# A change to a kernel

A Trainium2 kernel in Tile. Each change is traced through the code before it is run; then its result is given, and at the end why.

## The inputs

From the reference program:

~~~python
kernel_name = 'mk_sandwich_d1_jaxref_r4_2120cc'
_drawn_inputs = setup_inputs
def setup_inputs(seed: int=0):
    np.random.seed(seed)
    _w = jnp.asarray
    def _L0_attn_setup():
        import jax, jax.numpy as jnp
        import numpy as np
        DIM = 512
        HIDDEN = 1024
        BATCH = 4
        SEQ = 512
        key = jax.random.key(seed)
        ks = jax.random.split(key, 4)
        scale_in = 1.0 / np.sqrt(DIM)
        scale_out = 1.0 / np.sqrt(HIDDEN)
        return {'x': jax.random.normal(ks[0], (BATCH, SEQ, DIM), dtype=jnp.float32), 'W_in': jax.random.normal(ks[1], (HIDDEN, DIM), dtype=jnp.float32) * scale_in, 'b_in': jnp.zeros((HIDDEN,), dtype=jnp.float32), 'W_out': jax.random.normal(ks[2], (DIM, HIDDEN), dtype=jnp.float32) * scale_out, 'b_out': jnp.zeros((DIM,), dtype=jnp.float32), 'gamma': jnp.ones((HIDDEN,), dtype=jnp.float32), 'beta': jnp.zeros((HIDDEN,), dtype=jnp.float32)}
    _L0_attn_in = _L0_attn_setup()
    def _L0_ffn_setup():
        import jax, jax.numpy as jnp
        import numpy as np
        B, S, H, I = (1, 64, 512, 1536)
        def _quantized_matmul(x, w, scale):
            wq = w.astype(jnp.float8_e4m3fn).astype(x.dtype)
            y = jnp.einsum('bsi,io->bso', x, wq)
            return y * scale
        key = jax.random.key(seed)
        ks = jax.random.split(key, 7)
        return {'x': jax.random.normal(ks[0], (B, S, H), dtype=jnp.float32), 'gate_w': jax.random.normal(ks[1], (H, I), dtype=jnp.float32) * 0.02, 'up_w': jax.random.normal(ks[2], (H, I), dtype=jnp.float32) * 0.02, 'down_w': jax.random.normal(ks[3], (I, H), dtype=jnp.float32) * 0.02, 'gate_scale': jax.random.uniform(ks[4], (I,), dtype=jnp.float32, minval=0.5, maxval=1.5), 'up_scale': jax.random.uniform(ks[5], (I,), dtype=jnp.float32, minval=0.5, maxval=1.5), 'down_scale': jax.random.uniform(ks[6], (H,), dtype=jnp.float32, minval=0.5, maxval=1.5)}
    _L0_ffn_in = _L0_ffn_setup()
    _d = {'L0_attn_x': _L0_attn_in['x'], 'L0_attn_W_in': _L0_attn_in['W_in'], 'L0_attn_b_in': _L0_attn_in['b_in'], 'L0_attn_W_out': _L0_attn_in['W_out'], 'L0_attn_b_out': _L0_attn_in['b_out'], 'L0_attn_gamma': _L0_attn_in['gamma'], 'L0_attn_beta': _L0_attn_in['beta'], 'L0_ffn_gate_w': _L0_ffn_in['gate_w'], 'L0_ffn_up_w': _L0_ffn_in['up_w'], 'L0_ffn_down_w': _L0_ffn_in['down_w'], 'L0_ffn_gate_scale': _L0_ffn_in['gate_scale'], 'L0_ffn_up_scale': _L0_ffn_in['up_scale'], 'L0_ffn_down_scale': _L0_ffn_in['down_scale']}
    _x0 = _d['L0_attn_x']
    _d['L0_attn_x'] = jax.random.normal(jax.random.fold_in(jax.random.key(seed), 1), (2, 1024, 512), dtype=_x0.dtype)
    del _x0
    return _d
def setup_inputs(seed=0):
    import zlib
    import numpy as np
    out = dict(_drawn_inputs(seed))
    spreads = {'L0_attn_b_in': (0.0, 0.1),
     'L0_attn_b_out': (0.0, 0.1),
     'L0_attn_gamma': (1.0, 0.2),
     'L0_attn_beta': (0.0, 0.1)}
    factors = {}
    for name, (base, spread) in spreads.items():
        noise = np.random.default_rng([zlib.crc32(name.encode()), seed]).standard_normal(out[name].shape)
        drawn = base * np.exp(spread * noise) if base else spread * noise
        out[name] = jnp.asarray(drawn.astype(out[name].dtype))
    for name, factor in factors.items():
        out[name] = (out[name] * factor).astype(out[name].dtype)
    return out
~~~

## The kernel

This version passes the check below.

~~~python
from contextlib import ExitStack
import concourse.bass as bass
import concourse.tile as tile
from concourse import mybir
from concourse._compat import with_exitstack
from concourse.masks import make_identity
F32 = mybir.dt.float32
I32 = mybir.dt.int32
AF = mybir.ActivationFunctionType
ALU = mybir.AluOpType
PSUM = bass.MemoryType.PSUM
P = 128
EPS = 1e-5
EXP_MASK = 0x7F800000
HALF_BIT = 0x00400000
MAGIC_MIN = 1.5 * 2.0**14
F8_OVER = 1.58e33
@with_exitstack
def rnn_then_quantized_glu(
    ctx: ExitStack,
    tc: tile.TileContext,
    x: bass.AP,
    w_in: bass.AP,
    w_out: bass.AP,
    per_hidden: bass.AP,
    per_ffn: bass.AP,
    b_out: bass.AP,
    down_scale: bass.AP,
    gate_w: bass.AP,
    up_w: bass.AP,
    down_w: bass.AP,
    out: bass.AP,
):
    nc = tc.nc
    B, S, D = x.shape
    H = w_in.shape[1]
    I = gate_w.shape[1]
    ND, NH, NI = D // P, H // P, I // P
    T = P
    NCHUNK = S // T
    J = NH * B
    N = B * T
    const = ctx.enter_context(tc.tile_pool(name="const", bufs=1))
    weights = ctx.enter_context(tc.tile_pool(name="weights", bufs=1))
    xpool = ctx.enter_context(tc.tile_pool(name="xpool", bufs=3))
    seqp = ctx.enter_context(tc.tile_pool(name="seqp", bufs=2))
    work = ctx.enter_context(tc.tile_pool(name="work", bufs=2))
    small = ctx.enter_context(tc.tile_pool(name="small", bufs=4))
    fpool = ctx.enter_context(tc.tile_pool(name="fpool", bufs=NI + 4))
    ps_t = ctx.enter_context(tc.tile_pool(name="ps_t", bufs=1, space=PSUM))
    ps_u = ctx.enter_context(tc.tile_pool(name="ps_u", bufs=2, space=PSUM))
    ps_y = ctx.enter_context(tc.tile_pool(name="ps_y", bufs=2, space=PSUM))
    ps_g = ctx.enter_context(tc.tile_pool(name="ps_g", bufs=3, space=PSUM))
    x_tiles = {}
    def load_x(c):
        xt = xpool.tile([P, B, D], F32, tag="x", name=f"x_{c}")
        nc.sync.dma_start(out=xt, in_=x[:, c * T : (c + 1) * T, :].rearrange("b p d -> p b d"))
        x_tiles[c] = xt
    load_x(0)
    hid = const.tile([P, 3, NH], F32, name="hid")
    nc.sync.dma_start(out=hid, in_=per_hidden)
    win_sb = weights.tile([P, ND, H], F32, name="win_sb")
    for dc in range(ND):
        nc.sync.dma_start(out=win_sb[:, dc, :], in_=w_in[dc * P : (dc + 1) * P, :])
    load_x(1)
    gate_sb = weights.tile([P, ND, I], F32, name="gate_sb")
    up_sb = weights.tile([P, ND, I], F32, name="up_sb")
    down_sb = weights.tile([P, NI, D], F32, name="down_sb")
    wout_sb = weights.tile([P, NH, D], F32, name="wout_sb")
    for dst, src in ((gate_sb, gate_w), (up_sb, up_w)):
        for dc in range(ND):
            nc.sync.dma_start(out=dst[:, dc, :], in_=src[dc * P : (dc + 1) * P, :])
    for g in range(NI // 4):
        nc.sync.dma_start(
            out=down_sb[:, 4 * g : 4 * g + 4, :],
            in_=down_w[4 * g * P : (4 * g + 4) * P, :].rearrange("(c p) d -> p c d", p=P),
        )
    nc.sync.dma_start(out=wout_sb, in_=w_out.rearrange("(c p) d -> p c d", p=P))
    ffs = const.tile([P, 2, NI], F32, name="ffs")
    nc.sync.dma_start(out=ffs, in_=per_ffn)
    bout_bc = const.tile([P, D], F32, name="bout_bc")
    nc.sync.dma_start(out=bout_bc, in_=b_out.partition_broadcast(P))
    dsc_bc = const.tile([P, D], F32, name="dsc_bc")
    nc.sync.dma_start(out=dsc_bc, in_=down_scale.partition_broadcast(P))
    ident = const.tile([P, P], F32, name="ident")
    make_identity(nc, ident)
    mhalf = const.tile([P, 1], F32, name="mhalf")
    nc.vector.memset(mhalf, -0.5)
    bias_u = const.tile([P, NH], F32, name="bias_u")
    nc.vector.tensor_tensor(bias_u, hid[:, 0, :], hid[:, 1, :], ALU.add)
    coef = const.tile([P, NH, B, 2], F32, name="coef")
    nc.vector.memset(coef, 0.0)
    for b in range(B):
        nc.vector.tensor_copy(coef[:, :, b, 1], hid[:, 2, :])
    coef2 = coef.rearrange("p h b k -> p (h b k)")
    def stats(src):
        st = small.tile([P, nc.vector.BN_STATS_DIM], F32, tag="st", name="st")
        nc.vector.bn_stats(st, src)
        mv = small.tile([P, nc.vector.BN_AGGR_DIM], F32, tag="mv", name="mv", bufs=6)
        nc.vector.bn_aggr(mv, st)
        var = small.tile([P, 1], F32, tag="var", name="var")
        nc.gpsimd.tensor_scalar(var, mv[:, 1:2], EPS, None, ALU.add)
        rstd = small.tile([P, 1], F32, tag="rstd", name="rstd", bufs=6)
        nc.gpsimd.tensor_tensor(rstd, var, mhalf, ALU.pow)
        return mv, rstd
    def normed(dst, src, mv_rstd):
        mv, rstd = mv_rstd
        nc.vector.tensor_scalar(dst, src, mv[:, 0:1], rstd, ALU.subtract, ALU.mult)
    def transposed(dst, src, b):
        pt = ps_t.tile([P, ND, P], F32, tag="pt", name="pt")
        for dc in range(ND):
            nc.tensor.transpose(pt[:, dc, :], src[:, dc * P : (dc + 1) * P], ident)
        nc.scalar.copy(dst[:, :, b * P : (b + 1) * P], pt)
    def quantize_units(w):
        flat = w.rearrange("p c n -> p (c n)")
        units = []
        for s in range(0, flat.shape[1], 512):
            ws = flat[:, s : s + 512]
            def unit(ws=ws):
                m = work.tile([P, 512], F32, tag="qm", name="qm")
                t = work.tile([P, 512], F32, tag="qt", name="qt")
                nc.scalar.activation(t, ws, AF.Copy, scale=2.0**20)
                nc.vector.tensor_scalar(
                    m.bitcast(I32), t.bitcast(I32), EXP_MASK, HALF_BIT, ALU.bitwise_and, ALU.bitwise_or
                )
                nc.vector.scalar_tensor_tensor(t, m, MAGIC_MIN, ws, ALU.max, ALU.add)
                nc.vector.scalar_tensor_tensor(m, m, MAGIC_MIN, t, ALU.max, ALU.subtract)
                nc.vector.scalar_tensor_tensor(t, m, F8_OVER, m, ALU.mult, ALU.mult)
                nc.vector.scalar_tensor_tensor(ws, t, 0.0, m, ALU.mult, ALU.subtract)
            units.append(unit)
        return units
    pairs = {}
    def pre_units(c):
        xt = x_tiles[c]
        held = {}
        def first():
            held["xT"] = work.tile([P, ND, N], F32, tag="xT", name=f"xT_{c}")
            pairs[c] = seqp.tile([P, T + 1, J, 2], F32, tag="pairs", name=f"pairs_{c}")
        def stat(b):
            held["s", b] = stats(xt[:, b, :])
        def norm(b):
            held["n", b] = work.tile([P, D], F32, tag="xn", name=f"xn_{c}_{b}")
            normed(held["n", b], xt[:, b, :], held["s", b])
        def trans(b):
            transposed(held["xT"], held["n", b], b)
        def mm(hc):
            pu = held["u", hc] = ps_u.tile([P, N], F32, tag="pu", name=f"pu_{c}_{hc}")
            for dc in range(ND):
                nc.tensor.matmul(
                    pu,
                    lhsT=win_sb[:, dc, hc * P : (hc + 1) * P],
                    rhs=held["xT"][:, dc, :],
                    start=(dc == 0),
                    stop=(dc == ND - 1),
                )
        def evac(hc):
            nc.scalar.activation(
                pairs[c][:, 0:T, hc * B : (hc + 1) * B, 1].rearrange("p t b -> p b t"),
                held["u", hc].rearrange("p (b t) -> p b t", b=B),
                AF.Identity,
                bias=bias_u[:, hc : hc + 1],
            )
        def step(hc):
            if hc < NH:
                mm(hc)
            if hc >= 1:
                evac(hc - 1)
        units = [first]
        units += [lambda b=b: stat(b) for b in range(B)]
        units += [lambda b=b: norm(b) for b in range(B)]
        units += [lambda b=b: trans(b) for b in range(B)]
        units += [lambda hc=hc: step(hc) for hc in range(NH + 1)]
        return units
    def y_units(c):
        xt = x_tiles[c]
        held = {}
        def mm(b):
            py = held["p", b] = ps_y.tile([P, D], F32, tag="py", name=f"py_{c}_{b}")
            for hc in range(NH):
                nc.tensor.matmul(
                    py,
                    lhsT=pairs[c][:, 1 : T + 1, hc * B + b, 0],
                    rhs=wout_sb[:, hc, :],
                    start=(hc == 0),
                    stop=(hc == NH - 1),
                )
        def evac(b):
            y = held["y", b] = work.tile([P, D], F32, tag="y", name=f"y_{c}_{b}")
            nc.vector.tensor_tensor(y, held["p", b], bout_bc, ALU.add)
            held["s", b] = stats(y)
        def resid(b):
            y = held["y", b]
            normed(y, y, held["s", b])
            nc.vector.tensor_tensor(xt[:, b, :], xt[:, b, :], y, ALU.add)
        return (
            [lambda b=b: mm(b) for b in range(B)]
            + [lambda b=b: evac(b) for b in range(B)]
            + [lambda b=b: resid(b) for b in range(B)]
        )
    def ffn_units(c):
        x1 = x_tiles[c]
        held = {}
        def first():
            held["hT"] = work.tile([P, ND, N], F32, tag="xT", name=f"hT_{c}")
        def stat(b):
            held["s", b] = stats(x1[:, b, :])
        def norm(b):
            held["n", b] = work.tile([P, D], F32, tag="xn", name=f"h_{c}_{b}")
            normed(held["n", b], x1[:, b, :], held["s", b])
        def trans(b):
            transposed(held["hT"], held["n", b], b)
        def mm(fc):
            pg = held["g", fc] = ps_g.tile([P, 2, N], F32, tag="pg", name=f"pg_{c}_{fc}")
            for k, w in enumerate((gate_sb, up_sb)):
                for dc in range(ND):
                    nc.tensor.matmul(
                        pg[:, k, :],
                        lhsT=w[:, dc, fc * P : (fc + 1) * P],
                        rhs=held["hT"][:, dc, :],
                        start=(dc == 0),
                        stop=(dc == ND - 1),
                    )
        def evac(fc):
            pg = held["g", fc]
            g = work.tile([P, N], F32, tag="gate", name=f"gate_{c}_{fc}")
            nc.scalar.activation(g, pg[:, 0, :], AF.Silu, scale=ffs[:, 0, fc : fc + 1])
            f = held["f", fc] = fpool.tile([P, N], F32, tag="f", name=f"f_{c}_{fc}")
            nc.vector.scalar_tensor_tensor(f, pg[:, 1, :], ffs[:, 1, fc : fc + 1], g, ALU.mult, ALU.mult)
        def step(fc):
            if fc < NI:
                mm(fc)
            if fc >= 1:
                evac(fc - 1)
        def down(b):
            pd = held["d", b] = ps_y.tile([P, D], F32, tag="py", name=f"pd_{c}_{b}")
            for fc in range(NI):
                nc.tensor.matmul(
                    pd,
                    lhsT=held["f", fc][:, b * P : (b + 1) * P],
                    rhs=down_sb[:, fc, :],
                    start=(fc == 0),
                    stop=(fc == NI - 1),
                )
        def devac(b):
            o = held["o", b] = work.tile([P, D], F32, tag="o", name=f"o_{c}_{b}")
            nc.vector.tensor_tensor(o, held["d", b], dsc_bc, ALU.mult)
            held["t", b] = stats(o)
        def fin(b):
            o = held["o", b]
            normed(o, o, held["t", b])
            nc.vector.tensor_tensor(o, o, x1[:, b, :], ALU.add)
            nc.sync.dma_start(out=out[b, c * T : (c + 1) * T, :], in_=o)
        units = [first]
        for f, n in ((stat, B), (norm, B), (trans, B), (step, NI + 1), (down, B), (devac, B), (fin, B)):
            units += [lambda f=f, i=i: f(i) for i in range(n)]
        return units
    for unit in pre_units(0):
        unit()
    nc.vector.memset(pairs[0][:, 0, :, 0], 0.0)
    for c in range(NCHUNK):
        units = []
        if c == 0:
            units += quantize_units(gate_sb) + quantize_units(up_sb)
        if c >= 1:
            units += y_units(c - 1)
        if c + 1 < NCHUNK:
            units += pre_units(c + 1)
        if c == 0:
            units += quantize_units(down_sb)
        if c >= 1:
            units += ffn_units(c - 1)
        if 1 <= c and c + 2 < NCHUNK:
            units.append(lambda c=c: load_x(c + 2))
        if c == 0 and NCHUNK > 2:
            load_x(2)
        done = 0
        for t in range(T):
            z = small.tile([P, J, 2], F32, tag="z", name=f"z_{c}_{t}")
            nc.vector.tensor_tensor_scan(
                z.rearrange("p j k -> p (j k)"),
                coef2,
                pairs[c][:, t, :, :].rearrange("p j k -> p (j k)"),
                0.0,
                ALU.mult,
                ALU.add,
            )
            if t == T - 1 and c + 1 < NCHUNK:
                for unit in units[done:]:
                    unit()
                done = len(units)
                nc.scalar.activation(pairs[c + 1][:, 0, :, 0], z[:, :, 1], AF.Tanh)
            nc.scalar.activation(pairs[c][:, t + 1, :, 0], z[:, :, 1], AF.Tanh)
            upto = (t + 1) * len(units) // T
            for unit in units[done:upto]:
                unit()
            done = max(done, upto)
    for unit in y_units(NCHUNK - 1) + ffn_units(NCHUNK - 1):
        unit()
def kernel(**inputs):
    import numpy as np
    import concourse.bacc as bacc
    from concourse.bass_utils import run_bass_kernel_spmd
    a = {k[3:]: np.asarray(v) for k, v in inputs.items()}
    def columns(*names):
        return np.ascontiguousarray(np.stack([a[n].reshape(-1, P).T for n in names], axis=1))
    laid = {
        "x": np.ascontiguousarray(a["attn_x"]),
        "w_in": np.ascontiguousarray(a["attn_W_in"].T),
        "w_out": np.ascontiguousarray(a["attn_W_out"].T),
        "per_hidden": columns("attn_b_in", "attn_beta", "attn_gamma"),
        "per_ffn": columns("ffn_gate_scale", "ffn_up_scale"),
        "b_out": np.ascontiguousarray(a["attn_b_out"]),
        "down_scale": np.ascontiguousarray(a["ffn_down_scale"]),
        "gate_w": np.ascontiguousarray(a["ffn_gate_w"]),
        "up_w": np.ascontiguousarray(a["ffn_up_w"]),
        "down_w": np.ascontiguousarray(a["ffn_down_w"]),
    }
    nc = bacc.Bacc("TRN2", target_bir_lowering=False, num_devices=1)
    args = [
        nc.dram_tensor(f"in_{n}_dram", v.shape, mybir.dt.from_np(v.dtype), kind="ExternalInput").ap()
        for n, v in laid.items()
    ]
    args.append(nc.dram_tensor("out_dram", laid["x"].shape, F32, kind="ExternalOutput").ap())
    with tile.TileContext(nc) as tc:
        rnn_then_quantized_glu(tc, *args)
    r = run_bass_kernel_spmd(nc, [{f"in_{n}_dram": v for n, v in laid.items()}], core_ids=[0])
    return r.results[0]["out_dram"]
~~~

## The check

Each version is built for the chip and then run in the instruction-level simulator with its race detector on. The run must end, and the outputs must be finite and agree with the reference within bounds. A version can fail by a data race, a semaphore race, a deadlock, NaN or inf, wrong values, a read of memory that it has not written, or a refusal by the build. The simulator fills memory that was never written with NaN and refuses most reads of bytes that still belong to an earlier tile. Tile gives a tile its slot at its first write; tiles of one tag take their slots in the order in which the code first writes them, while other ready work may be reordered; a deadlock over slots is found when the kernel is built. The race detector takes semaphore waits and drains, with what follows from them, as order. Queue order serves between TensorE's matmuls and transposes, except in the row-tile case below; on another engine it does not order a compute instruction's write after an earlier compute instruction's read, whatever the distance. It also counts as data races, when nothing orders them, two engines on one PSUM bank and 32-partition quadrant, reads included; two matmuls from different row tiles of one tiling mode into one bank and quadrant; and two Pool instructions in which different Q7 cores both read or both write the same 16 partitions, the cores being counted from each operand's start partition. A wait on an engine's compute instruction covers its earlier compute instructions. Most reads of SBUF or PSUM bytes last written under another tensor's name are refused, padding included.

## Change 1, to the kernel above

~~~diff
--- before.py
+++ after.py
@@ -5,9 +5,12 @@
 from concourse._compat import with_exitstack
 from concourse.masks import make_identity
 F32 = mybir.dt.float32
+F32R = mybir.dt.float32r
+F8 = mybir.dt.float8e4
 I32 = mybir.dt.int32
 AF = mybir.ActivationFunctionType
 ALU = mybir.AluOpType
+AX = mybir.AxisListType
 PSUM = bass.MemoryType.PSUM
 P = 128
 EPS = 1e-5
@@ -15,8 +18,491 @@
 HALF_BIT = 0x00400000
 MAGIC_MIN = 1.5 * 2.0**14
 F8_OVER = 1.58e33
+G = 8
+WARM = 96
 @with_exitstack
-def rnn_then_quantized_glu(
+def segmented(
+    ctx: ExitStack,
+    tc: tile.TileContext,
+    x: bass.AP,
+    w_in: bass.AP,
+    w_out: bass.AP,
+    per_hidden: bass.AP,
+    per_ffn: bass.AP,
+    b_out: bass.AP,
+    down_scale: bass.AP,
+    gate_w: bass.AP,
+    up_w: bass.AP,
+    down_w: bass.AP,
+    out: bass.AP,
+    flag: bass.AP,
+):
+    nc = tc.nc
+    B, S, D = x.shape
+    H = w_in.shape[1]
+    I = gate_w.shape[1]
+    ND, NH, NI = D // P, H // P, I // P
+    L = S // G
+    GB = G * B
+    WB = GB - 1
+    TT = P // GB
+    K = 2 * TT
+    N = K * GB
+    NB = L // K
+    x_tok = x.rearrange("b (g s) d -> s (b g) d", g=G)
+    out_tok = out.rearrange("b (g s) d -> s (b g) d", g=G)
+    const = ctx.enter_context(tc.tile_pool(name="const", bufs=1))
+    weights = ctx.enter_context(tc.tile_pool(name="weights", bufs=1))
+    states = ctx.enter_context(tc.tile_pool(name="states", bufs=1))
+    small = ctx.enter_context(tc.tile_pool(name="small", bufs=4))
+    ps_t = ctx.enter_context(tc.tile_pool(name="ps_t", bufs=1, space=PSUM))
+    ps_y = ctx.enter_context(tc.tile_pool(name="ps_y", bufs=2, space=PSUM))
+    ps_d = ctx.enter_context(tc.tile_pool(name="ps_d", bufs=2, space=PSUM))
+    ps_g = ctx.enter_context(tc.tile_pool(name="ps_g", bufs=3, space=PSUM))
+    gate_sb = weights.tile([P, ND, I], F32R, name="gate_sb")
+    up_sb = weights.tile([P, ND, I], F32R, name="up_sb")
+    down_sb = weights.tile([P, NI, D], F32R, name="down_sb")
+    wout_sb = weights.tile([P, NH, D], F32, name="wout_sb")
+    hid = const.tile([P, 3, NH], F32, name="hid")
+    ident = const.tile([P, P], F32, name="ident")
+    mhalf = const.tile([P, 1], F32, name="mhalf")
+    bias_u = const.tile([P, NH], F32, name="bias_u")
+    coef = const.tile([P, NH, GB], F32, name="coef")
+    coefw = const.tile([P, NH, WB], F32, name="coefw")
+    ones = const.tile([P, 1], F32, name="ones")
+    ffs = const.tile([P, 2, NI], F32, name="ffs")
+    bout_bc = const.tile([P, D], F32, name="bout_bc")
+    dsc_bc = const.tile([P, D], F32, name="dsc_bc")
+    W_PIECE = 768
+    pieces = [
+        t.rearrange("p c n -> p (c n)")[:, i : i + W_PIECE]
+        for t in (gate_sb, up_sb, down_sb)
+        for i in range(0, ND * I, W_PIECE)
+    ]
+    n_sums = len(pieces)
+    sums = const.tile([P, n_sums], F32, name="sums")
+    def constants():
+        make_identity(nc, ident)
+        nc.gpsimd.memset(mhalf, -0.5)
+        nc.vector.memset(ones, 1.0)
+        nc.vector.tensor_tensor(bias_u, hid[:, 0, :], hid[:, 1, :], ALU.add)
+        nc.vector.tensor_copy(coef, hid[:, 2, :].unsqueeze(2).broadcast_to([P, NH, GB]))
+        nc.vector.tensor_copy(coefw, hid[:, 2, :].unsqueeze(2).broadcast_to([P, NH, WB]))
+    def stats(src):
+        st = small.tile([P, nc.vector.BN_STATS_DIM], F32, tag="st", name="st")
+        nc.vector.bn_stats(st, src)
+        return mean_rstd(st)
+    def mean_rstd(st):
+        mv = small.tile([P, nc.vector.BN_AGGR_DIM], F32, tag="mv", name="mv", bufs=8)
+        nc.vector.bn_aggr(mv, st)
+        var = small.tile([P, 1], F32, tag="var", name="var")
+        nc.gpsimd.tensor_scalar(var, mv[:, 1:2], EPS, 1.0, ALU.add, ALU.mult)
+        rstd = small.tile([P, 1], F32, tag="rstd", name="rstd", bufs=8)
+        nc.gpsimd.tensor_tensor(rstd, var, mhalf, ALU.pow)
+        return mv[:, 0:1], rstd
+    def transposed(pt, src):
+        for dc in range(ND):
+            nc.tensor.transpose(pt[:, dc, :], src[:, dc * P : (dc + 1) * P], ident)
+    us = {}
+    early = ExitStack()
+    win_p = early.enter_context(tc.tile_pool(name="win_p", bufs=1))
+    xp = early.enter_context(tc.tile_pool(name="xp", bufs=6))
+    xw = early.enter_context(tc.tile_pool(name="xw", bufs=2))
+    wst = early.enter_context(tc.tile_pool(name="wst", bufs=3))
+    first = NB - WARM // K
+    order = list(range(first, NB)) + list(range(first))
+    held = {}
+    win_sb = win_p.tile([P, ND, H], F32, name="win_sb")
+    def load_x(n, j, queue=nc.sync):
+        i = 2 * order[n] + j
+        held["x", n, j] = xp.tile([P, D], F32, tag="x", name=f"x_{i}")
+        queue.dma_start(out=held["x", n, j], in_=x_tok[i * TT : (i + 1) * TT])
+    def load_win(i):
+        at = slice(i * H // 4, (i + 1) * H // 4)
+        nc.sync.dma_start(out=win_sb[:, :, at], in_=w_in.rearrange("(c p) n -> p c n", p=P)[:, :, at])
+    todo = []
+    for dst, src in ((gate_sb, gate_w), (up_sb, up_w)):
+        todo += [(dst, src, a, k, I // 3) for a in range(ND) for k in range(3)]
+    todo += [(down_sb, down_w, a, 0, D) for a in range(NI)]
+    n_quant = len(todo)
+    def load_w(i):
+        dst, src, a, k, w = todo[i]
+        held["ws", i] = wst.tile([P, w], F32, tag="ws", name="ws")
+        nc.sync.dma_start(out=held["ws", i], in_=src[a * P : (a + 1) * P, k * w : (k + 1) * w])
+    def quant(i):
+        q = held["q", i] = wst.tile([P, todo[i][4]], F8, tag="q", name="q")
+        nc.scalar.activation(q, held["ws", i], AF.Copy, saturate=False)
+    def expand(i, scalar=False):
+        dst, _, a, k, w = todo[i]
+        dst = dst[:, a, k * w : (k + 1) * w]
+        if scalar:
+            nc.scalar.copy(dst, held["q", i])
+        else:
+            nc.vector.tensor_copy(dst, held["q", i])
+    HD = D // 2
+    def stat(n, j, h):
+        if h == 0:
+            held["st", n, j] = small.tile([P, 2, nc.vector.BN_STATS_DIM], F32, tag="st2", name=f"st_{n}_{j}")
+        st = held["st", n, j]
+        nc.vector.bn_stats(st[:, h, :], held["x", n, j][:, h * HD : (h + 1) * HD])
+        if h == 1:
+            held["mr", n, j] = mean_rstd(st)
+    def norm(n, j, h):
+        m, r = held["mr", n, j]
+        xt = held["x", n, j][:, h * HD : (h + 1) * HD]
+        nc.vector.tensor_scalar(xt, xt, m, r, ALU.subtract, ALU.mult)
+    def trans_x(n, j):
+        pool, tag = ((ps_y, "py"), (ps_d, "pd"))[j]
+        pt = held["px", n, j] = pool.tile([P, ND, P], F32, tag=tag, name=f"px_{n}_{j}")
+        transposed(pt, held["x", n, j])
+        if j == 0:
+            held["xT", n] = xw.tile([P, ND, N], F32, tag="xT", name=f"xT_{n}")
+    def copy_x(n, j, h):
+        c = slice(h * ND // 2, (h + 1) * ND // 2)
+        nc.vector.tensor_copy(held["xT", n][:, c, j * P : (j + 1) * P], held["px", n, j][:, c, :])
+    def mm_u(n, hc):
+        if hc == 0:
+            us[order[n]] = states.tile([P, NH, K, GB], F32, name=f"us_{n}")
+        pu = held["u", n, hc] = ps_g.tile([P, 2, N], F32, tag="pg", name=f"pu_{n}_{hc}")
+        for dc in range(ND):
+            nc.tensor.matmul(
+                pu[:, 0, :],
+                lhsT=win_sb[:, dc, hc * P : (hc + 1) * P],
+                rhs=held["xT", n][:, dc, :],
+                start=(dc == 0),
+                stop=(dc == ND - 1),
+            )
+    def evac_u(n, hc):
+        nc.scalar.activation(
+            us[order[n]][:, hc],
+            held["u", n, hc][:, 0, :].rearrange("p (t q) -> p t q", t=K),
+            AF.Identity,
+            bias=bias_u[:, hc : hc + 1],
+        )
+    run = {"state": None}
+    s0 = const.tile([P, NH, GB], F32, name="s0")
+    nc.gpsimd.memset(s0.rearrange("p h (b g) -> p h b g", b=B)[:, :, :, 0], 0.0)
+    def warm_step(k, t, last):
+        z = small.tile([P, NH, WB], F32, tag="zw", name=f"zw_{k}_{t}", bufs=2)
+        u = us[k][:, :, t, 0:WB]
+        if run["state"] is None:
+            z = u
+        else:
+            nc.vector.tensor_tensor(z, coefw, run["state"], ALU.mult)
+            nc.vector.tensor_tensor(z, z, u, ALU.add)
+        s = small.tile([P, NH, WB], F32, tag="sw", name=f"sw_{k}_{t}", bufs=2)
+        nc.scalar.activation(s, z, AF.Tanh)
+        run["state"] = s
+        if last:
+            for b in range(B):
+                q = slice(b * G, (b + 1) * G - 1)
+                nc.vector.tensor_copy(s0[:, :, b * G + 1 : (b + 1) * G], s[:, :, q])
+            run["state"] = s0
+    def main_step(k, t):
+        z = small.tile([P, NH, GB], F32, tag="z", name=f"z_{k}_{t}", bufs=2)
+        nc.vector.tensor_tensor(z, coef, run["state"], ALU.mult)
+        nc.vector.tensor_tensor(z, z, us[k][:, :, t], ALU.add)
+        nc.scalar.activation(us[k][:, :, t], z, AF.Tanh)
+        run["state"] = us[k][:, :, t]
+    def step(n, t):
+        if n < WARM // K:
+            warm_step(order[n], t, n == WARM // K - 1 and t == K - 1)
+        else:
+            main_step(order[n], t)
+    load_x(0, 0)
+    load_x(0, 1, nc.scalar)
+    nc.scalar.dma_start(out=hid, in_=per_hidden)
+    load_win(0)
+    load_x(1, 0)
+    load_win(1)
+    load_x(1, 1)
+    load_win(2)
+    load_win(3)
+    load_x(2, 0)
+    load_x(2, 1)
+    for i in range(3):
+        load_w(i)
+    constants()
+    for j in range(2):
+        for h in range(2):
+            stat(0, j, h)
+    for j in range(2):
+        for h in range(2):
+            norm(0, j, h)
+        trans_x(0, j)
+    for j in range(2):
+        for h in range(2):
+            copy_x(0, j, h)
+    for j in range(2):
+        for h in range(2):
+            stat(1, j, h)
+    for hc in range(NH):
+        mm_u(0, hc)
+        if hc in (4, 5):
+            trans_x(1, hc - 4)
+        if hc == 0:
+            for j in range(2):
+                for h in range(2):
+                    norm(1, j, h)
+        if hc in (5, 6):
+            for h in range(2):
+                copy_x(1, hc - 5, h)
+        if hc == 6:
+            for j in range(2):
+                for h in range(2):
+                    stat(2, j, h)
+        evac_u(0, hc)
+        if hc in (4, 5, 6):
+            quant(hc - 4)
+            expand(hc - 4)
+            load_w(hc - 1)
+    load_x(3, 0)
+    load_x(3, 1)
+    nc.sync.dma_start(out=ffs, in_=per_ffn)
+    nc.sync.dma_start(out=bout_bc, in_=b_out.partition_broadcast(P))
+    nc.sync.dma_start(out=dsc_bc, in_=down_scale.partition_broadcast(P))
+    qi = 3
+    for n in range(NB - 1):
+        mine = []
+        for t in range(K):
+            step(n, t)
+            if t % 2 == 0:
+                mm_u(n + 1, t // 2)
+            if t in (4, 6) and n + 2 < NB:
+                trans_x(n + 2, (t - 4) // 2)
+            if t % 2 == 0 and t:
+                evac_u(n + 1, t // 2 - 1)
+            if t in (1, 3, 5, 9, 13) and qi < n_quant and (t < 13 or n < 5):
+                quant(qi)
+                mine.append(qi)
+                if qi + 3 < n_quant:
+                    load_w(qi + 3)
+                qi += 1
+            if t in (4, 5, 6, 11) and mine:
+                expand(mine.pop(0))
+            if t == 15 and mine:
+                expand(mine.pop(0), scalar=True)
+            if n + 2 < NB:
+                if t < 4:
+                    norm(n + 2, t // 2, t % 2)
+                if 7 <= t < 11:
+                    copy_x(n + 2, (t - 7) // 2, (t - 7) % 2)
+            if n + 3 < NB and t >= 12:
+                stat(n + 3, (t - 12) // 2, t % 2)
+            if n + 4 < NB and t in (10, 11):
+                load_x(n + 4, t - 10)
+            if n == 1 and t == 8:
+                nc.sync.dma_start(out=wout_sb, in_=w_out.rearrange("(c p) d -> p c d", p=P))
+        assert not mine
+        evac_u(n + 1, NH - 1)
+    assert qi == n_quant
+    early.close()
+    late = ctx.enter_context(ExitStack())
+    hw = late.enter_context(tc.tile_pool(name="hw", bufs=2))
+    xr = late.enter_context(tc.tile_pool(name="xr", bufs=4))
+    yw = late.enter_context(tc.tile_pool(name="yw", bufs=2))
+    fw = late.enter_context(tc.tile_pool(name="fw", bufs=2))
+    def load_r(i):
+        held["x", i] = xr.tile([P, D], F32, tag="xr", name=f"xr_{i}")
+        nc.sync.dma_start(out=held["x", i], in_=x_tok[i * TT : (i + 1) * TT])
+    def mm_y(i):
+        k, t0 = i // 2, (i % 2) * TT
+        py = held["py", i] = ps_y.tile([P, D], F32, tag="py", name=f"py_{i}")
+        for hc in range(NH):
+            nc.tensor.matmul(
+                py,
+                lhsT=us[k][:, hc, t0 : t0 + TT, :].rearrange("p t q -> p (t q)"),
+                rhs=wout_sb[:, hc, :],
+                start=(hc == 0),
+                stop=(hc == NH - 1),
+            )
+    def y_in(i):
+        y = held["y", i] = yw.tile([P, D], F32, tag="y", name=f"y_{i}", bufs=1)
+        nc.vector.tensor_tensor(y, held["py", i], bout_bc, ALU.add)
+        held["ymr", i] = stats(y)
+    def y_resid(i):
+        m, r = held["ymr", i]
+        x1 = held["x", i]
+        nc.vector.scalar_tensor_tensor(x1, held["y", i], r, x1, ALU.mult, ALU.add)
+        c = held["c", i] = small.tile([P, 1], F32, tag="c", name=f"c_{i}", bufs=8)
+        nc.gpsimd.tensor_tensor(c, m, r, ALU.mult)
+        held["xmr", i] = stats(x1)
+    def y_norm(i):
+        m, r = held["xmr", i]
+        h = held["h", i] = yw.tile([P, D], F32, tag="h", name=f"h_{i}")
+        nc.vector.tensor_scalar(h, held["x", i], m, r, ALU.subtract, ALU.mult)
+    def trans_h(i):
+        pt = held["ph", i] = ps_t.tile([P, ND, P], F32, tag="pt", name=f"ph_{i}")
+        transposed(pt, held["h", i])
+    def split_h(i):
+        k, j = i // 2, i % 2
+        if j == 0:
+            held["hT", k] = hw.tile([P, ND, N], F32R, tag="hT", name=f"hT_{k}")
+            held["hL", k] = hw.tile([P, ND, N], F32R, tag="hL", name=f"hL_{k}")
+        hT, hL = (held[a, k][:, :, j * P : (j + 1) * P] for a in ("hT", "hL"))
+        nc.scalar.copy(hT, held["ph", i])
+        nc.vector.tensor_tensor(hL, held["ph", i], hT.bitcast(F32), ALU.subtract)
+    def mm_g(i):
+        k, fc = divmod(i, NI)
+        pg = held["g", i] = ps_g.tile([P, 2, N], F32, tag="pg", name=f"pg_{i}")
+        for n, w in enumerate((gate_sb, up_sb)):
+            for dc in range(ND):
+                for part in ("hT", "hL"):
+                    nc.tensor.matmul(
+                        pg[:, n, :],
+                        lhsT=w[:, dc, fc * P : (fc + 1) * P],
+                        rhs=held[part, k][:, dc, :],
+                        start=(dc == 0 and part == "hT"),
+                        stop=(dc == ND - 1 and part == "hL"),
+                    )
+    def gate(i):
+        g = held["gate", i] = fw.tile([P, N], F32, tag="gate", name=f"gate_{i}")
+        nc.scalar.activation(g, held["g", i][:, 0, :], AF.Silu, scale=ffs[:, 0, i % NI : i % NI + 1])
+    def f_in(i):
+        f = held["f", i] = fw.tile([P, N], F32, tag="f", name=f"f_{i}")
+        nc.vector.scalar_tensor_tensor(
+            f, held["g", i][:, 1, :], ffs[:, 1, i % NI : i % NI + 1], held["gate", i], ALU.mult, ALU.mult
+        )
+        fH = held["fH", i] = fw.tile([P, N], F32R, tag="fH", name=f"fH_{i}")
+        nc.scalar.copy(fH, f)
+    def f_low(i):
+        fL = held["fL", i] = fw.tile([P, N], F32R, tag="fL", name=f"fL_{i}")
+        nc.vector.tensor_tensor(fL, held["f", i], held["fH", i].bitcast(F32), ALU.subtract)
+    def down(i, j):
+        k, fc = divmod(i, NI)
+        if fc == 0:
+            held["d", 2 * k + j] = ps_d.tile([P, D], F32, tag="pd", name=f"pd_{k}_{j}")
+        for part in ("fH", "fL"):
+            nc.tensor.matmul(
+                held["d", 2 * k + j],
+                lhsT=held[part, i][:, j * P : (j + 1) * P],
+                rhs=down_sb[:, fc, :],
+                start=(fc == 0 and part == "fH"),
+                stop=(fc == NI - 1 and part == "fL"),
+            )
+    def o_in(i):
+        o = held["o", i] = yw.tile([P, D], F32, tag="o", name=f"o_{i}")
+        nc.vector.tensor_tensor(o, held["d", i], dsc_bc, ALU.mult)
+    def o_stat(i):
+        held["omr", i] = stats(held["o", i])
+    def o_out(i):
+        m, r = held["omr", i]
+        o = held["o", i]
+        c = small.tile([P, 1], F32, tag="cc", name=f"cc_{i}")
+        nc.vector.scalar_tensor_tensor(c, m, r, held["c", i], ALU.mult, ALU.add)
+        nc.vector.scalar_tensor_tensor(o, o, r, held["x", i], ALU.mult, ALU.add)
+        nc.vector.tensor_scalar(o, o, c, None, ALU.subtract)
+        nc.sync.dma_start(out=out_tok[i * TT : (i + 1) * TT], in_=o)
+    def check_piece(n):
+        junk = fw.tile([P, W_PIECE], F8, tag="junk", name=f"junk_{n}", bufs=1)
+        nc.scalar.activation(
+            junk, pieces[n].bitcast(F32), AF.Copy, accum_out=sums[:, n : n + 1], saturate=False
+        )
+    def verdict():
+        bad = small.tile([P, NH, GB], F32, tag="bad", name="bad", bufs=1)
+        nc.vector.memset(bad, 0.0)
+        ends = us[NB - 1][:, :, K - 1, :]
+        for b in range(B):
+            q = slice(b * G, (b + 1) * G - 1)
+            nc.vector.tensor_tensor(bad[:, :, q], ends[:, :, q], s0[:, :, b * G + 1 : (b + 1) * G], ALU.not_equal)
+        bad2 = small.tile([P, 2], F32, tag="bad2", name="bad2", bufs=1)
+        nc.vector.tensor_reduce(bad2[:, 0:1], bad, AX.XY, ALU.max)
+        off = small.tile([P, n_sums], F32, tag="off", name="off", bufs=1)
+        nc.vector.tensor_scalar(off, sums, 0.0, 0.0, ALU.mult, ALU.not_equal)
+        nc.vector.tensor_reduce(bad2[:, 1:2], off, AX.X, ALU.max)
+        pf = ps_t.tile([P, ND, P], F32, tag="pt", name="pf")
+        nc.tensor.matmul(pf[0:1, 0, 0:2], lhsT=ones, rhs=bad2, start=True, stop=True)
+        n = small.tile([1, 1], F32, tag="n", name="n", bufs=1)
+        nc.vector.tensor_reduce(n, pf[0:1, 0, 0:2], AX.X, ALU.add)
+        nc.vector.tensor_copy(flag, n)
+    for i in range(4):
+        load_r(i)
+    for i in range(2):
+        mm_y(i)
+    n = NB - 1
+    for t in range(K):
+        step(n, t)
+        if t == 9:
+            y_in(0)
+        if t == 11:
+            y_resid(0)
+        if t == 14:
+            y_norm(0)
+    mm_y(2)
+    y_in(1)
+    y_resid(1)
+    y_norm(1)
+    for i in range(2):
+        trans_h(i)
+        split_h(i)
+    STEPS = {0: 2, 1: 4, 4: 5, 7: 1, 8: 1, 9: 1, 10: 1, 11: 1}
+    last = NB * NI - 1
+    t = 0
+    for i in range(last + 3):
+        k, fc = divmod(i, NI)
+        more = k + 1 < NB
+        if i <= last:
+            mm_g(i)
+        if i >= 2:
+            for j in range(2):
+                down(i - 2, j)
+        if fc == 1 and more and k:
+            mm_y(2 * k + 2)
+        if fc == 4 and more:
+            mm_y(2 * k + 3)
+        if fc in (5, 9) and more:
+            trans_h(2 * k + 2 + (fc - 5) // 4)
+        if 1 <= i <= last + 1:
+            gate(i - 1)
+            f_in(i - 1)
+        if k + 2 < NB:
+            for _ in range(STEPS.get(fc, 0) // 2):
+                main_step(k + 2, t)
+                t = (t + 1) % K
+        if fc == 1 and k:
+            for a in (o_in, o_stat, o_out):
+                for j in range(2):
+                    a(2 * k - 2 + j)
+            if more:
+                for j in range(2):
+                    load_r(2 * k + 2 + j)
+        if more:
+            if fc == 2:
+                y_in(2 * k + 2)
+            if fc == 3:
+                y_resid(2 * k + 2)
+            if fc == 4:
+                y_norm(2 * k + 2)
+            if fc == 5:
+                y_in(2 * k + 3)
+            if fc == 6:
+                split_h(2 * k + 2)
+                y_resid(2 * k + 3)
+            if fc == 8:
+                y_norm(2 * k + 3)
+            if fc == 10:
+                split_h(2 * k + 3)
+        if 1 <= i <= last + 1:
+            f_low(i - 1)
+        if k + 2 < NB:
+            for _ in range(STEPS.get(fc, 0) - STEPS.get(fc, 0) // 2):
+                main_step(k + 2, t)
+                t = (t + 1) % K
+            if fc in (3, 6, 9, 11):
+                check_piece(4 * k + (3, 6, 9, 11).index(fc))
+        if k + 2 == NB and fc == 7:
+            verdict()
+def rnn_then_quantized_glu(tc: tile.TileContext, *args):
+    nc = tc.nc
+    with tc.tile_pool(name="verdict", bufs=1) as pool:
+        flag = pool.tile([1, 1], I32, name="flag")
+        with tc.manual_schedule():
+            segmented(tc, *args, flag)
+        redo = nc.values_load(flag[0:1, 0:1], min_val=0, max_val=2 * P)
+        with tc.If(redo > 0, preferred_fallthrough_block=False):
+            sequential(tc, *args)
+@with_exitstack
+def sequential(
     ctx: ExitStack,
     tc: tile.TileContext,
     x: bass.AP,
@@ -40,17 +526,17 @@
     NCHUNK = S // T
     J = NH * B
     N = B * T
-    const = ctx.enter_context(tc.tile_pool(name="const", bufs=1))
-    weights = ctx.enter_context(tc.tile_pool(name="weights", bufs=1))
-    xpool = ctx.enter_context(tc.tile_pool(name="xpool", bufs=3))
-    seqp = ctx.enter_context(tc.tile_pool(name="seqp", bufs=2))
-    work = ctx.enter_context(tc.tile_pool(name="work", bufs=2))
-    small = ctx.enter_context(tc.tile_pool(name="small", bufs=4))
-    fpool = ctx.enter_context(tc.tile_pool(name="fpool", bufs=NI + 4))
-    ps_t = ctx.enter_context(tc.tile_pool(name="ps_t", bufs=1, space=PSUM))
-    ps_u = ctx.enter_context(tc.tile_pool(name="ps_u", bufs=2, space=PSUM))
-    ps_y = ctx.enter_context(tc.tile_pool(name="ps_y", bufs=2, space=PSUM))
-    ps_g = ctx.enter_context(tc.tile_pool(name="ps_g", bufs=3, space=PSUM))
+    const = ctx.enter_context(tc.tile_pool(name="g_const", bufs=1))
+    weights = ctx.enter_context(tc.tile_pool(name="g_weights", bufs=1))
+    xpool = ctx.enter_context(tc.tile_pool(name="g_xpool", bufs=3))
+    seqp = ctx.enter_context(tc.tile_pool(name="g_seqp", bufs=2))
+    work = ctx.enter_context(tc.tile_pool(name="g_work", bufs=2))
+    small = ctx.enter_context(tc.tile_pool(name="g_small", bufs=4))
+    fpool = ctx.enter_context(tc.tile_pool(name="g_fpool", bufs=NI + 4))
+    ps_t = ctx.enter_context(tc.tile_pool(name="g_ps_t", bufs=1, space=PSUM))
+    ps_u = ctx.enter_context(tc.tile_pool(name="g_ps_u", bufs=2, space=PSUM))
+    ps_y = ctx.enter_context(tc.tile_pool(name="g_ps_y", bufs=2, space=PSUM))
+    ps_g = ctx.enter_context(tc.tile_pool(name="g_ps_g", bufs=3, space=PSUM))
     x_tiles = {}
     def load_x(c):
         xt = xpool.tile([P, B, D], F32, tag="x", name=f"x_{c}")
~~~

### Trace

1. The hunks in order.
- Constants: `F32R`, `F8`, `AX`, `G = 8`, `WARM = 96`.
- New `segmented`: pools const, weights, states, small; PSUM pools `ps_t` 1, `ps_y` 2, `ps_d` 2, `ps_g` 3; scoped pools early (`win_p`, `xp`, `xw`, `wst`) and late (`hw`, `xr`, `yw`, `fw`).
- New weight path: DMA to `ws`, ScalarE to F8 `q`, expansion into F32R weights.
- New recurrence: `warm_step`, `main_step`, `s0`, `verdict`, `flag`.
- New wrapper: `manual_schedule`, `values_load`, `tc.If`; the old body becomes `sequential` with pools renamed `g_*`.

2. Sizes: B=2, S=1024, L=128, GB=16, WB=15, TT=8, K=16, N=256, NB=8; `first` = 2 and `order` = 2..7, 0, 1.

3. SBUF space is close, so it is added in bytes per partition, padding each slot to 32.
- weights: 3×24576 + 16384 = 90112. states: 8 × 8192 = 65536.
- early: 16384 + 6×2048 + 2×4096 + 3×2048 + 3×512 = 44544.
- late: 16384 + 8192 + 10240 + 8192 + 768 = 43776, below early, whose place it takes.
- const: 96+512+32+32+512+480+32+96+2048+2048+96+512 = 6496.
- small: statistics tags 1024, `zw`/`sw`/`z` 2944, `c`/`cc` 384, verdict tiles 672, total 5024.
- flag: 32. Sum 211744. The Trainium skill's SBUF page gives about 208 KiB usable, 212992. It fits by about 1,200.
- `sequential` opens after `segmented` returns and adds only the flag's 32 to its old total.

4. PSUM: every tile is 2048 bytes; 1+2+2+3 = 8 banks. The gate and up groups share a bank, but the up group starts after the gate group ends. The PSUM page says that a starting matmul clears bits, not data, so the gate half survives.

5. Input pipeline. `load_x` covers n=0..3 before the loop, then n+4 at t 10, 11. Does the seventh x tile overwrite a live one? With six slots, (3,0) takes the slot of (0,0), whose `trans_x(0, 0)` is already written; in trip n, block n+4 takes the slots of n+1, transposed one trip earlier. `stat(n+3)` runs at t 12–15, its `norm` at t 0–3 of the next trip, its transposes at 4 and 6, its copies at 7–10. `xT` for n+2 takes the slot of n, whose matmuls ended in the previous trip.

6. Projection. `mm_u(n+1, t // 2)` at even t gives hc 0..7; evacuation follows one behind, and `evac_u(n + 1, NH - 1)` closes the trip. `step(n+1, 0)` therefore reads a fully written `us`. Column order: `x_tok` rows are (step, b·8+g), so column j·128 + 16·tt + q; evacuation splits as (t q), which agrees.

7. Weights: 12+12+12 = 36 pieces. Three are done in the preamble. Trips 0–4 quantize five each (t 1,3,5,9,13), trips 5–6 four each: 3+25+8 = 36. Pops at 4,5,6,11 and 15 empty `mine` every trip, so both asserts hold. `load_w(qi+3)` follows the quantization that frees its slot. Are the values right? Weights near 0.02·normal are far from the F8 overflow region, and the old code's smallest step, 2^-9, is that of a bias-7 e4m3 format. The expanded F8 values are short enough for float32r.

8. Recurrence. Warm trips n=0..5 run blocks 2..7 for q 0..14, starting with `z = u`, 96 steps. The `zw` tile of that first call is never written nor read; a slot comes only at a first write. The last warm step copies s[0:7] to s0[1:8] and s[8:15] to s0[9:16]; GpSimd's memset wrote columns 0 and 8. All 16 columns are written before main step 0. No later code writes `s0`, so `verdict` still reads the warm result.

9. Could the warm start give wrong states? gamma is near exp(0.2·noise) and tanh contracts under inputs of unit spread, so 96 steps should converge. If a column differs, `not_equal` against the true segment end sets `bad`, the sum is at most 256 = `2 * P`, and `sequential` recomputes everything. Either branch gives right values.

10. Tail. The last trip finishes block 1. STEPS sums to 2+4+5+5 = 16, so iteration k runs block k+2 whole. For k=1, `mm_y(4)` at fc 1 reads block 2, done at k=0. `verdict` at k=6, fc 7 needs block 7, done at k=5. `check_piece` indices run 0..23, filling all `sums` columns before `verdict`.

11. Slots in the tail. `load_r(2k+2)` takes the slot of 2k-2, just after `o_out`. `ps_t`: transpose at fc 5, split at 6, `pf` at 7 (k=6), transpose at 9, split at 10; each is evacuated before the next writer in program order, so no cycle. `y` has one slot: written at fc 2, consumed at 3, written at 5, consumed at 6. `pd` for the new k starts at i=12k+2, after `o_in` at 12k+1. At i=97, `down(95)` precedes the final `o_in`.

12. Arithmetic. `y_resid` stores x + y·r and keeps c = m·r; the following normalization ignores a row constant, and `o_out` subtracts m·r + c. This is correct. `hT`+`hL` and `fH`+`fL` restore what float32r drops, using residuals taken after rounding.

13. Operand legality. GpSimd touches only SBUF. `split_h`, `f_in` and `y_in` each have one PSUM input, within the VectorE limit on the PSUM page. `gate` (ScalarE) and `f_in` (VectorE) share a bank, but `f_in` reads the gate result and so waits. The DMA pairs a [128, 512] tile with an [8,16,512] view: element counts and order match, while its acceptance by the builder is not shown. The Trainium skill does not say; likewise for `saturate`.

14. Weighing: no slot, index or ordering fault appears. The riskiest access is the in-place `us` reuse, closed by the STEPS sum of 16 before each `mm_y`; the residual risk lies in builder acceptance and the narrow space. The forecast is a pass.

Verdict before the run: it passes the check (chance of passing: 82 in 100).

### Result

The version passed the check. It also gave the right result on a Trainium2 chip.

## Why change 1 passed

A near version deadlocked:

~~~text
DeadlockException: Deadlock detected!
Tile py_2_1619 (needed by I-1620, InstMatmult from kernel.py::312) is waiting for a slot of tag 'py' of pool 'ps_y' (bufs=2); all of that tag's slots are held by py_0_1601, py_1_1610.
If the tiles on a line above must be live at the same time, raise bufs= for their tag or give some of them another tag.
  line 809, in kernel: with tile.TileContext(nc) as tc:
~~~

From that version to this one:

~~~diff
--- before.py
+++ after.py
@@ -418,5 +418,5 @@
     for i in range(4):
         load_r(i)
-    for i in range(3):
+    for i in range(2):
         mm_y(i)
     n = NB - 1
@@ -429,4 +429,5 @@
         if t == 14:
             y_norm(0)
+    mm_y(2)
     y_in(1)
     y_resid(1)
~~~

The easiest place to break is tag `py` of pool `ps_y`, which has `bufs=2`. `mm_y(0)` and `mm_y(1)` fill both slots before the step loop. The first reader that can free `py_0` is `y_in(0)`, written inside that loop at `if t == 9`. `mm_y(2)` stands after the loop, so its slot is freed by an earlier-written read.

The near version ran `for i in range(3)` before the loop. Its message says `py_2` waits for a slot of `'py'` while `py_0` and `py_1` hold both. Their readers, `y_in(0)` and `y_in(1)`, come later in the text, and the segmented body is traced under `tc.manual_schedule()`. That the writer blocks its own later releasers is likely, and the message pins the tag and holders. The rule comes from the message: live tiles of a tag cannot exceed `bufs`.

Placement also protects the data. `mm_y(2)` reads `us[1]`, and `order[7]` is 1, so the last loop turns that block into states. The near version would have read raw inputs there: not run, since the build stopped.

Later `py` tiles alternate safely: `mm_y(3)` follows `y_in(1)`, and `mm_y(4)` follows `y_in(2)`. The chip run also gave the right result.

The trace in hindsight. The forecast was right. Step 11 tests `ps_t`, `y` and `pd` and never tag `py`, where the near version broke; the decisive place went unexamined.

Step 14 is false: "closed by the STEPS sum of 16 before each `mm_y`". `STEPS` completes blocks 2 to 7, which feed `mm_y(4)` to `mm_y(15)`. Blocks 0 and 1, read by `mm_y(0)` to `mm_y(3)`, are completed by `step`.

Step 7's float32r claim and step 9's convergence were guesses. The passing result settles the builder's acceptance of `saturate`, `manual_schedule` and the DMA view, and the space sum of 211744 bytes fits.

To carry over. When a matmul is issued early under a manual schedule, count the live tiles of its PSUM tag against `bufs`, find the read that frees its slot, and check that this read does not itself wait, by data or by its engine's order, for that matmul. Check also that its operand block has already been finished by that point.
